# A change to a kernel

A Trainium2 kernel in raw Bass. Each change is traced through the code before it is run; then its result is given, and at the end why.

## The inputs

The reference program's inputs, by name, type and shape:

~~~text
x: float32 [32, 64, 256]
ctx_1024: float32 [32, 64, 128]
pos_1xS: int32 [1, 64]
mask_BxS2_bk0: bool [32, 64]
mask_BxS_ik0: int32 [32, 64]
L0_xattn_ln_q_g: float32 [256]
L0_xattn_ln_q_b: float32 [256]
L0_xattn_Wq: float32 [256, 1024]
L0_xattn_Wkv: float32 [128, 2048]
L0_xattn_Wo: float32 [1024, 256]
L0_xattn_attn_gate: float32 [1]
L0_xattn_ln_ff_g: float32 [256]
L0_xattn_ln_ff_b: float32 [256]
L0_xattn_W1: float32 [256, 1024]
L0_xattn_W2: float32 [1024, 256]
L0_xattn_ff_gate: float32 [1]
L1_xattn_W_mem: float32 [256, 128]
L1_xattn_W_gate: float32 [256, 512]
L1_xattn_b_gate: float32 [256]
L1_xattn_norm_w: float32 [256]
L2_xattn_ln_in_w: float32 [256]
L2_xattn_ln_post_attn_w: float32 [256]
L2_xattn_ln_post_cross_w: float32 [256]
L2_xattn_v_qkv: float32 [256, 768]
L2_xattn_l_qkv: float32 [256, 768]
L2_xattn_v_dense: float32 [256, 256]
L2_xattn_l_dense: float32 [256, 256]
L2_xattn_cq_w: float32 [256, 128]
L2_xattn_ckv_w: float32 [128, 256]
L2_xattn_cdense_w: float32 [128, 256]
L2_xattn_v_gate: float32 [256, 688]
L2_xattn_v_up: float32 [256, 688]
L2_xattn_v_down: float32 [688, 256]
L2_xattn_l_gate: float32 [256, 688]
L2_xattn_l_up: float32 [256, 688]
L2_xattn_l_down: float32 [688, 256]
L3_xattn_ln_q_g: float32 [256]
L3_xattn_ln_q_b: float32 [256]
L3_xattn_Wq: float32 [256, 1024]
L3_xattn_Wkv: float32 [128, 2048]
L3_xattn_Wo: float32 [1024, 256]
L3_xattn_attn_gate: float32 [1]
L3_xattn_ln_ff_g: float32 [256]
L3_xattn_ln_ff_b: float32 [256]
L3_xattn_W1: float32 [256, 1024]
L3_xattn_W2: float32 [1024, 256]
L3_xattn_ff_gate: float32 [1]
~~~

## The kernel

This version passes the check below. Parts that the changes do not touch are left out, as marked.

~~~python
from contextlib import ExitStack
import numpy as np
import concourse.bass as bass
from concourse import mybir
ALU = mybir.AluOpType
ACT = mybir.ActivationFunctionType
AX = mybir.AxisListType
F32 = mybir.dt.float32
F32R = mybir.dt.float32r
BF16 = mybir.dt.bfloat16
I32 = mybir.dt.int32
U8 = mybir.dt.uint8
P = 128
BATCH = 32
SEQ = 64
TOK = BATCH * SEQ
D = 256
DC = D // P
CTX = 128
TILES = TOK // P
SORTED = TILES + 1
BT = 2
BLK = BT * P
NB = TOK // BLK
BB = BLK // SEQ
HEADS = 16
PAIRS = HEADS // 2
# ... lines 28 to 56 left out
    def __init__(self, core, name, banks, jobs):
        self.banks = banks
        self.full = [core.sem(f"{name}_full{b}") for b in banks]
        self.empty = [core.sem(f"{name}_empty{b}") for b in banks]
        self.at, fills, drains = {}, [0] * len(banks), [0] * len(banks)
        for n, (job, d) in enumerate(jobs):
            b = n % len(banks)
            self.at[job] = (b, fills[b], drains[b], d)
            fills[b] += 1
            drains[b] += d
        self.fills, self.drains = fills, drains
    def bank(self, job):
        return self.banks[self.at[job][0]]
    def full_of(self, job):
        return self.full[self.at[job][0]]
    def empty_of(self, job):
        return self.empty[self.at[job][0]]
    def filled(self, job, t):
        b, fills, _, _ = self.at[job]
        return t * self.fills[b] + fills + 1
# ... lines 77 to 79 left out
    def drained(self, job, t):
        b, _, drains, d = self.at[job]
        return t * self.drains[b] + drains + d
# ... lines 83 to 89 left out
def f32(part):
    return part.bitcast(F32)
# ... lines 92 to 94 left out
class Core:
    def __init__(self, nc, ctx, dram, out):
        self.nc, self.ctx, self.dram, self.out = nc, ctx, dram, out
        def sb(name, shape, dt=F32):
            return ctx.enter_context(nc.sbuf_tensor(name, shape, dt))
# ... lines 100 to 111 left out
        self.vm = sb("vm", [P, TILES + BT])
        self.not_vm = sb("not_vm", [P, TILES + BT])
        self.rope = sb("rope", [P, 32])
        self.rank = sb("rank", [P, TILES], I32)
        self.pick = sb("pick", [P, SORTED], I32)
# ... lines 117 to 130 left out
        self.low = -(-nc.sbuf_base // 64) * 64
        self.high = nc.sbuf_top // 64 * 64
        self.psum = ctx.enter_context(nc.psum_tensor("psum", [P, 8, 512], F32))
# ... lines 134 to 145 left out
    def sem(self, name):
        self.phase_sems.append(self.nc.alloc_semaphore(name=name))
        return self.phase_sems[-1]
# ... lines 149 to 162 left out
        at = [self.low_end[n]]
        def place(name, shape, dt=F32):
            size = int(np.prod(shape[1:])) * (2 if dt == BF16 else 4)
            size = -(-size // 64) * 64
            t = self.nc.alloc_sbuf_tensor_at(f"p{n}_{name}", shape, dt, offset=at[0])
            at[0] += size
            assert at[0] <= self.high_start[n], (n, name, at[0], self.high_start[n])
            return t
# ... lines 171 to 175 left out
class NextWeights:
    def __init__(self, core, n):
        self.core, self.n = core, n
        if n < len(WEIGHTS):
            self.landed = core.sem(f"w{n}_landed")
            self.high_done = core.sem(f"w{n}_high_done")
            self.low_done = core.sem(f"w{n}_low_done")
# ... lines 183 to 189 left out
    def split(self, pool, t, ready):
        if self.n >= len(WEIGHTS):
            return
        c = CHUNK[self.n]
        h, l = self.core.weights[self.n]
        at = bass.ds(t * c, c)
        raw = self.core.w_raw[:, 0:c]
        pool.wait_ge(self.landed, 16 * t + 16)
        pool.wait_ge(ready, 1)
        pool.tensor_copy(h[:, at], raw).then_inc(self.high_done, 1)
        pool.wait_ge(self.high_done, t + 1)
        pool.tensor_tensor(l[:, at], raw, f32(h[:, at]), ALU.subtract).then_inc(self.low_done, 1)
class Norm:
    def __init__(self, core, n, kind, eps, xn, ring, last_job, ready=None):
        self.core, self.kind, self.eps, self.xn, self.ring, self.last = core, kind, eps, xn, ring, last_job
        self.stats_done = core.sem(f"n{n}_stats")
        self.mean_done = core.sem(f"n{n}_mean")
        self.var_done = core.sem(f"n{n}_var")
        self.rstd_done = core.sem(f"n{n}_rstd")
        self.xn_done = core.sem(f"n{n}_xn")
        self.steps = 1 if kind == "layer" else 3
        self.outs = 2 * BT if kind == "experts" else BT
    def stats(self, dve, t, src=None):
        c = self.core
        for k in range(BT):
            row = c.x[:, bass.ds(t * BT + k, 1), :].squeeze(1) if src is None else src[:, k, :]
# ... lines 216 to 236 left out
    def normalise(self, dve, t):
# ... lines 238 to 241 left out
        for k in range(BT):
            row = c.x[:, bass.ds(t * BT + k, 1), :].squeeze(1)
# ... lines 244 to 252 left out
    def scale_rows(self, act, t):
# ... lines 254 to 257 left out
        for k in range(BT):
            row = c.x[:, bass.ds(t * BT + k, 1), :].squeeze(1)
            act.activation(self.xn[:, k, 0, :], row, ACT.Copy, scale=c.rstd[:, k:k + 1]).then_inc(self.xn_done, 1)
class Turned:
    def __init__(self, core, n, norm, ring, jobs, y, xh, xl, gain, shift):
        self.core, self.norm, self.ring, self.jobs = core, norm, ring, jobs
        self.y, self.xh, self.xl, self.gain, self.shift = y, xh, xl, gain, shift
        self.high_done = core.sem(f"t{n}_high")
        self.split_done = core.sem(f"t{n}_split")
# ... lines 267 to 269 left out
        for j, job in enumerate(self.jobs):
# ... lines 271 to 280 left out
        for j, job in enumerate(self.jobs):
# ... lines 282 to 290 left out
    def high(self, act, t):
        n = len(self.jobs)
        for j, job in enumerate(self.jobs):
            part = slice(j * DC, (j + 1) * DC)
            act.wait_ge(self.ring.empty_of(job), self.ring.drained(job, t))
            act.activation(self.xh[:, part, :], self.y[:, part, :], ACT.Copy).then_inc(self.high_done, 1)
    def low(self, eng, t):
        n = len(self.jobs)
        for j, job in enumerate(self.jobs):
            part = slice(j * DC, (j + 1) * DC)
            eng.wait_ge(self.high_done, n * t + j + 1)
            eng.tensor_tensor(self.xl[:, part, :], self.y[:, part, :], f32(self.xh[:, part, :]), ALU.subtract)\
               .then_inc(self.split_done, 1)
    def split(self, dve, t):
        n = len(self.jobs)
        for j, job in enumerate(self.jobs):
            part = slice(j * DC, (j + 1) * DC)
            dve.wait_ge(self.ring.empty_of(job), self.ring.drained(job, t))
            dve.tensor_copy(self.xh[:, part, :], self.y[:, part, :]).then_inc(self.high_done, 1)
            dve.wait_ge(self.high_done, n * t + j + 1)
            dve.tensor_tensor(self.xl[:, part, :], self.y[:, part, :], f32(self.xh[:, part, :]), ALU.subtract)\
               .then_inc(self.split_done, 1)
# ... lines 313 to 315 left out
        for j, job in enumerate(self.jobs):
# ... lines 317 to 325 left out
        for j, job in enumerate(self.jobs):
# ... lines 327 to 340 left out
def keep_clock(pe, core, bank, n):
    for _ in range(n):
        pe.matmul(core.psum[:, bank, :], core.ident_b[:, :], wide(core.causal[:, :], 1, 8), start=True, stop=True)
class Softmax:
    def __init__(self, core, n, place, ring, read_job, banks=(0, 2)):
        self.core, self.ring, self.read_job, self.banks = core, ring, read_job, banks
        self.e = place("e", [P, BT, HEADS, SEQ])
        self.top = place("top", [P, BT, HEADS])
        self.total = place("total", [P, BT, HEADS])
        self.inverse = place("inverse", [P, BT, HEADS])
        self.scored = core.sem(f"s{n}_scored")
        self.top_done = core.sem(f"s{n}_top")
        self.less_done = core.sem(f"s{n}_less")
        self.exp_done = core.sem(f"s{n}_exp")
        self.total_done = core.sem(f"s{n}_total")
        self.inverse_done = core.sem(f"s{n}_inverse")
        self.ready = core.sem(f"s{n}_ready")
    def scores(self, k):
        at = self.banks[k]
        return self.core.psum[:, at:at + 2, :].rearrange("p b (h j) -> p (b h) j", j=SEQ)
    def less_top(self, dve, t, k):
        dve.wait_ge(self.scored, BT * t + k + 1)
        dve.tensor_reduce(self.top[:, k, :], self.scores(k), AX.X, ALU.max).then_inc(self.top_done, 1)
        dve.wait_ge(self.top_done, BT * t + k + 1)
        if not first(t):
            job = self.read_job[k]
            dve.wait_ge(self.ring.full_of(job), self.ring.filled(job, t - 1))
        dve.tensor_tensor(self.e[:, k], self.scores(k), wide(self.top[:, k, :], 2, SEQ), ALU.subtract)\
           .then_inc(self.less_done, 1)
    def exp(self, act, t, k):
        act.wait_ge(self.less_done, BT * t + k + 1)
        act.activation(self.e[:, k], self.e[:, k], ACT.Exp).then_inc(self.exp_done, 1)
    def sums(self, dve, t, k):
        dve.wait_ge(self.exp_done, BT * t + k + 1)
        dve.tensor_reduce(self.total[:, k, :], self.e[:, k], AX.X, ALU.add).then_inc(self.total_done, 1)
        dve.wait_ge(self.total_done, BT * t + k + 1)
        dve.reciprocal(self.inverse[:, k, :], self.total[:, k, :]).then_inc(self.inverse_done, 1)
    def divide(self, pool, t, k):
# ... lines 379 to 384 stand in the diff
        job = f"pt{k}{i}"
# ... lines 386 to 393 left out
        job = f"pt{k}{i}"
# ... lines 395 to 397 left out
def output_high(act, core, ring, job, dst, src, done, t):
    act.wait_ge(ring.full_of(job), ring.filled(job, t))
    act.activation(dst, src, ACT.Copy).then_inc(done, 1)
def output_low(dve, core, ring, job, dst, src, high, done, count, t):
    dve.wait_ge(done, count)
    dve.tensor_tensor(dst, src, f32(high), ALU.subtract).then_inc(ring.empty_of(job), 1)
# ... lines 404 to 406 left out
    for dst, src in zip(buf, (core.ctx_h, core.ctx_l)):
        dve.tensor_scalar(dst[:, :], f32(src[:, block_tokens(t)]), 1.0, None, ALU.mult).then_inc(sem, 1)
def setup(core):
    nc, dram = core.nc, core.dram
    place = core.placer(0)
    raw_ctx = place("raw_ctx", [P, TILES, CTX])
    mask8 = place("mask8", [P, TILES, SEQ // 4], I32)
    maskf = place("maskf", [P, TILES, SEQ])
    half_f = place("half_f", [P, P])
    types = place("types", [P, 2, TILES], I32)
    typef = place("typef", [P, 2, TILES])
# ... lines 418 to 429 stand in the diff
        return tables_sb[0:rows, a - KEPT:a - KEPT + n]
    loaded, tables, landed = core.sem("loaded"), core.sem("tables"), [core.sem(f"w0_landed{c}") for c in range(4)]
# ... lines 432 to 440 stand in the diff
    per = TILES // GROUPS
# ... lines 442 to 444 left out
    with nc.Block() as block:
# ... lines 446 to 457 left out
        def _(pool):
            pool.memset(mask8[:, :, :], 0).then_inc(blank, 1)
            pool.memset(half_f[:, :], 0.0).then_inc(blank, 1)
            pool.memset(core.x[:, TILES:TILES + BT, :], 0.0).then_inc(core.begun, 1)
            pool.memset(core.spare[:, :], 0.0).then_inc(zeroed, 1)
# ... lines 463 to 474 stand in the diff
            pool.tensor_tensor(core.hm4[:, :], core.col("hm8")[:, 0:4], core.col("hm8")[:, 4:8], ALU.add).then_inc(zeroed, 1)
            pool.tensor_tensor(core.hm8[:, :], core.col("hm16")[:, 0:8], core.col("hm16")[:, 8:16], ALU.add).then_inc(zeroed, 1)
            pool.tensor_copy(core.half_sel[:, :], half_f[:, :]).then_inc(zeroed, 1)
            pool.tensor_copy(maskf[:, :, :], mask8[:, :, :].bitcast(U8)).then_inc(mask_done, 1)
            pool.wait_ge(mask_done, 1)
            pool.memset(core.mask_row[:, TILES:TILES + BT, :], 0.0).then_inc(mask_done, 1)
            pool.tensor_scalar(core.mask_row[:, 0:TILES, :], maskf[:, :, :], -1.0, -MASKED, ALU.add, ALU.mult).then_inc(mask_done, 1)
# ... lines 482 to 484 left out
        def _(pe):
            pe.wait_ge(loaded, 16)
            pe.wait_ge(tables, 16 * 8)
            for g in range(GROUPS):
                for i in range(per):
                    done = pe.transpose(core.psum[:, g, i * P:(i + 1) * P], raw_ctx[:, g * per + i, :], core.col("ident"))
# ... lines 491 to 506 stand in the diff
            at, _ = COLS["batch_sel"]
            for rows in (slice(0, 2), slice(SEQ, SEQ + 2)):
# ... lines 509 to 522 left out
        def _(dve):
            n = 0
            def chained(ins):
                nonlocal n
                n += 1
                ins.then_inc(steps, 1)
                dve.wait_ge(steps, n)
            dve.wait_ge(tables, 16 * 8)
            chained(dve.tensor_copy(posf[:, 0, :], pos[:, :]))
            chained(dve.tensor_scalar(posf[:, 1, :], posf[:, 0, :], 0.0, float(SEQ), ALU.is_lt, ALU.mult))
            chained(dve.tensor_tensor(posf[:, 2, :], posf[:, 1, :], posf[:, 0, :], ALU.add))
            chained(dve.tensor_scalar(posf[:, 0, :], posf[:, 2, :], 0.0, float(SEQ - 1), ALU.max, ALU.min))
            dve.tensor_scalar(onehot[:, :], posf[:, 0, :], table("tcol", SEQ), None, ALU.is_equal).then_inc(rope_done, 1)
# ... lines 536 to 565 stand in the diff
                dve.tensor_tensor(l[:, part], raw_w[:, part], f32(h[:, part]), ALU.subtract).then_inc(kept, 1)
def gated_attention(core, n, gate):
    nc, psum = core.nc, core.psum
    place = core.placer(n)
# ... lines 570 to 580 left out
    pt = place("pt", [P, BT, PAIRS, P])
    oh = place("oh", [P, PAIRS, BLK], F32R)
    ol = place("ol", [P, PAIRS, BLK], F32R)
    ring_x = Ring(core, f"x{n}", (2,), [("xt", 1)])
# ... lines 585 to 588 left out
    ring2 = Ring(core, f"o{n}", (6, 7),
                 [(f"{w}{k}{i}", 1) for k in range(BT) for w in ("pt", "av") for i in range(2)])
# ... lines 591 to 594 left out
    turned = Turned(core, n, norm, ring_x, ["xt"], y, xh, xl, f"g{n}", f"b{n}")
    soft = Softmax(core, n, place, ring2, ["pt01", "pt11"], (0, 0))
    following = NextWeights(core, n + 1)
    copied, out_high, started, masked, passed, wo_high, wo_split, placed, cleared, gathered = (
        core.sem(f"{s}{n}") for s in ("copied", "out_high", "started", "masked", "passed", "wo_high", "wo_split", "placed", "cleared",
                                      "gathered"))
# ... lines 601 to 914 left out
    nc, psum = core.nc, core.psum
    place = core.placer(n)
# ... lines 917 to 924 left out
    ring = Ring(core, f"f{n}", tuple(range(6)), [("xt", 1)] + [(f"h{i}", 1) for i in range(4)] + [("w2", 1)])
# ... lines 926 to 928 left out
    turned = Turned(core, n, norm, ring, ["xt"], y, xh, xl, f"g{n}", f"b{n}")
    following = NextWeights(core, n + 1)
# ... lines 931 to 1037 left out
    nc, psum = core.nc, core.psum
    place = core.placer(n)
# ... lines 1040 to 1048 left out
    pt = place("pt", [P, BT, P])
# ... lines 1050 to 1052 left out
    ring2 = Ring(core, "m2_", (4, 5, 6, 7), [("pt", 1), ("ct", 1), ("cx", 1), ("gt", 1)])
# ... lines 1054 to 1056 left out
    following = NextWeights(core, n + 1)
    sems = ("copied", "rows_ready", "x_high", "x_split", "top_done", "exp_done", "total_done", "inverse_done", "prob_ready",
            "ct_high", "fused_done", "zeroed")
    (copied, rows_ready, x_high, x_split, top_done, exp_done, total_done, inverse_done, prob_ready,
     ct_high, fused_done, zeroed) = (core.sem(f"m_{s}") for s in sems)
# ... lines 1062 to 1128 left out
                    done = pe.transpose(psum[:, ring2.bank("pt"), tile(k)], prob[:, k, :, :], core.col("ident"))
# ... lines 1130 to 1288 left out
def add_experts(dve, core, ring, jobs, mixed, t):
    for k, job in enumerate(jobs):
        row = core.x[:, bass.ds(BT * t + k, 1), :].squeeze(1)
# ... lines 1292 to 1294 left out
    for k, job in enumerate(jobs):
        row = core.x[:, bass.ds(BT * t + k, 1), :].squeeze(1)
# ... lines 1297 to 1301 left out
def self_attention(core, n):
    nc, psum = core.nc, core.psum
    place = core.placer(n)
    XC = 2 * DC
    HD = D // HEADS
# ... lines 1307 to 1312 left out
    pt = place("pt", [P, BT, PAIRS, P])
    oh, ol = (place(s, [P, DC, BLK], F32R) for s in ("oh", "ol"))
    ring_x = Ring(core, "sx_", (0, 1), [("xv", 1), ("xo", 1)])
    ring1 = Ring(core, "s1_", (4, 5), [("qk0", 1), ("qk1", 1), ("rt0", 2), ("v0", 2), ("rt1", 2), ("v1", 2)])
    ring2 = Ring(core, "s2_", (6, 7),
                 [("pt00", 1), ("pt01", 1), ("av0", 1), ("pt10", 1), ("pt11", 1), ("av1", 1), ("d0", 1), ("d1", 1)])
# ... lines 1319 to 1321 left out
    turned = Halved(core, n, norm, ring_x, ["xv", "xo"], None, xh, xl, f"g{n}", None)
    soft = Softmax(core, n, place, ring2, ["pt01", "pt11"])
    following = NextWeights(core, n + 1)
# ... lines 1325 to 1330 stand in the diff
            sweep(sp, lambda: following.load(sp, 0), lambda u: following.load(sp, u), lambda: None)
        @block.gpsimd
        def _(pool):
            def rotate(t):
                for k in range(BT):
                    pool.wait_ge(ring1.empty_of(f"qk{k}"), ring1.drained(f"qk{k}", t))
                    pool.tensor_tensor(turned_qk[:, k, :], by_cos[:, k, :], by_sin[:, k, :], ALU.add).then_inc(rotated, 1)
            def late(t):
                rotate(t)
                norm.invert(pool, t + 1)
# ... lines 1341 to 1349 stand in the diff
        def _(pe):
# ... lines 1351 to 1406 left out
            def project_out(t, k):
                job = f"d{k}"
                pe.wait_ge(ring2.empty_of(f"av{k}"), ring2.drained(f"av{k}", t))
# ... lines 1410 to 1414 left out
            def turn_rows(t):
# ... lines 1416 to 1436 stand in the diff
                turn_probabilities(pe, core, soft, ring2, u - 1, 0)
                project_qk(u, 1)
# ... lines 1439 to 1448 left out
                for k in range(BT):
# ... lines 1450 to 1456 stand in the diff
                for k in range(BT):
# ... lines 1458 to 1513 left out
        def _(dve):
# ... lines 1515 to 1520 left out
            def rotate(t, k):
# ... lines 1522 to 1531 left out
                dve.tensor_tensor(sin[:, :, half:HD], src[:, :, 0:half], wide(core.rope[:, HD + half:2 * HD], 1, heads), ALU.mult)\
                   .then_inc(ring1.empty_of(job), 1)
            def outputs(t, k):
# ... lines 1535 to 1540 stand in the diff
                turned.low_of_bank(dve, 0)
                for k in range(BT):
                    rotate(0, k)
# ... lines 1544 to 1549 stand in the diff
                soft.less_top(dve, 0, 1)
                turned.low_of_bank(dve, 1)
                for k in range(BT):
                    soft.sums(dve, 0, k)
            def step(u):
                rotate(u, 0)
                norm.stats(dve, u + 1)
                outputs(u - 1, 0)
                rotate(u, 1)
# ... lines 1559 to 1565 left out
                soft.sums(dve, u, 0)
# ... lines 1567 to 1572 stand in the diff
            sweep(dve, head, step, tail)
def cross_attention(core, n):
    nc, psum = core.nc, core.psum
    place = core.placer(n)
    HD = P // HEADS
# ... lines 1578 to 1586 left out
    pt = place("pt", [P, BT, PAIRS, P])
    oh, ol = (place(s, [P, BLK], F32R) for s in ("oh", "ol"))
    ring_x = Ring(core, "cx_", (4,), [("xt", 1)])
    ring1 = Ring(core, "c1_", (5,), [("q", 1), ("v0", 2), ("v1", 2)])
    ring_k = Ring(core, "ck_", (4, 5), [("k0", 1), ("k1", 1)])
    ring2 = Ring(core, "c2_", (6, 7),
                 [("pt00", 1), ("pt01", 1), ("pt10", 1), ("pt11", 1), ("av0", 1), ("av1", 1), ("cd", 1)])
    cq = [w.rearrange("p (c m) -> p c m", c=DC) for w in core.weight(n, "cq")]
# ... lines 1595 to 1603 stand in the diff
        def _(sp):
            sweep(sp, lambda: following.load(sp, 0), lambda u: following.load(sp, u), lambda: None)
        @block.gpsimd
        def _(pool):
            def bring_context(t):
                if not first(t):
                    pool.wait_ge(ring1.full_of("v1"), ring1.filled("v1", t - 1))
                for dst, src in zip((ch_b, cl_b), (core.ctx_h, core.ctx_l)):
                    pool.tensor_copy(dst[:, :], f32(src[:, block_tokens(t)])).then_inc(copied, 1)
            def scatter(t):
                pool.wait_ge(ring2.empty_of("cd"), ring2.drained("cd", t))
# ... lines 1615 to 1636 stand in the diff
            def project_keys(t):
                for job, before, last in (("k0", ring_x, "xt"), ("k1", ring1, "v1")):
                    if not first(t):
                        pe.wait_ge(before.empty_of(last), before.drained(last, t if job == "k0" else t - 1))
# ... lines 1641 to 1669 left out
            def weigh(t, k):
                job = f"av{k}"
                for i in range(2):
# ... lines 1673 to 1688 stand in the diff
                done.then_inc(ring2.full_of("cd"), 1)
            def turn_rows(t):
                if first(t):
                    pe.wait_ge(ring_k.empty_of("k0"), ring_k.drained("k0", 0))
                else:
                    pe.wait_ge(ring_k.empty_of("k0"), ring_k.drained("k0", t - 1))
                turned.transpose(pe, t)
            def head():
# ... lines 1697 to 1707 left out
                keep_clock(pe, core, 7, 6)
# ... lines 1709 to 1723 stand in the diff
                weigh(u - 1, 1)
                project_values(u, 1)
                project_keys(u + 1)
# ... lines 1727 to 1733 stand in the diff
                    weigh(NB - 1, k)
                project_out(NB - 1)
            sweep(pe, head, step, tail)
        def keep_values(copy, b, t, k):
            job = f"v{k}"
            src = psum[64 * b:64 * b + 64, ring1.bank(job), 0:P].rearrange("p (a e s d) -> p a e s d", a=4, e=2, s=2)
            for s in range(2):
                dst = vals[64 * s:64 * s + 64, 2 * k + b, :, :].rearrange("p a (e w) -> p a e w", e=2)
                copy(job, ring1.filled(job, t) if s == 0 else None, dst[:, :, :, s * HD:(s + 1) * HD], src[:, :, :, s, :], s == 1)
        @block.scalar
        def _(act):
# ... lines 1745 to 1754 left out
            def spread_keys(t):
                act.wait_ge(ring_k.full_of("k0"), ring_k.filled("k0", t))
                src = psum[:, ring_k.bank("k0"), 0:BLK].rearrange("p (b j) -> p b j", b=BB)
                for h in range(SHARE):
# ... lines 1759 to 1765 stand in the diff
                turned.scale(act, 0)
                turned.high(act, 0)
                keep_queries(0)
                norm.scale_rows(act, 1)
                act.wait_ge(cleared, 1)
                keep_values(copy, 0, 0, 0)
                soft.exp(act, 0, 0)
                turned.scale(act, 1)
# ... lines 1774 to 1782 stand in the diff
                soft.exp(act, u, 0)
                keep_output(u - 1, 0)
                keep_values(copy, 0, u, 0)
                turned.scale(act, u + 1)
# ... lines 1787 to 1795 stand in the diff
                    keep_output(NB - 1, k)
            sweep(act, head, step, tail)
        @block.vector
        def _(dve):
# ... lines 1800 to 1805 left out
            def spread_keys(t):
                dve.wait_ge(ring_k.full_of("k1"), ring_k.filled("k1", t))
                src = psum[:, ring_k.bank("k1"), 0:BLK].rearrange("p (b j) -> p b j", b=BB)
# ... lines 1809 to 1816 stand in the diff
                dve.tensor_tensor(rows, psum[:, ring2.bank("cd"), :].rearrange("p (k d) -> p k d", k=BT), rows, ALU.add)\
                   .then_inc(ring2.empty_of("cd"), 1)
            def head():
                norm.stats(dve, 0)
                spread_keys(0)
                turned.low(dve, 0)
                norm.stats(dve, 1)
                dve.wait_ge(cleared, 1)
# ... lines 1825 to 1847 stand in the diff
                    outputs(NB - 1, k)
                residual(NB - 1)
            sweep(dve, head, step, tail)
def experts(core, n):
    nc, psum = core.nc, core.psum
    place = core.placer(n)
# ... lines 1854 to 1862 left out
    ring_x = Ring(core, "ex_", (0,), [("xt", 1)])
# ... lines 1864 to 1866 left out
    turned = Turned(core, n, norm, ring_x, ["xt"], None, xh, xl, f"g{n}", None)
    following = NextWeights(core, n + 1)
# ... lines 1869 to 1997 left out
                    done = dve.scalar_tensor_tensor(xl[:, t % 2, c, :], psum[:, ring_x.bank("xt"), c * BLK:(c + 1) * BLK],
                                                    core.col(f"g{n}")[:, c:c + 1], f32(xh[:, t % 2, c, :]), ALU.mult, ALU.subtract)
# ... lines 2000 to 2033 left out
        core = Core(nc, ctx, dram, out)
# ... lines 2035 to 2052 left out
def _pack(a):
# ... lines 2054 to 2078 left out
        at, n = COLS[name]
# ... lines 2080 to 2094 left out
    inv = (1.0 / 10000.0 ** (np.arange(0, 16, 2, dtype=np.float32) / 16)).astype(np.float32)
    ang = np.outer(np.arange(SEQ, dtype=np.float32), inv).astype(np.float32)
    at, _ = COLS["cossin"]
# ... lines 2098 to 2104 left out
    after = np.concatenate([types[:, 1:], np.zeros((BATCH, 1), types.dtype)], 1)
# ... lines 2106 to 2110 left out
def kernel(**inputs):
# ... lines 2112 to 2115 left out
    dram = {k: nc.dram_tensor(f"in_{k}", v.shape, mybir.dt.from_np(v.dtype), kind="ExternalInput").ap() for k, v in packed.items()}
# ... lines 2117 to 2120 left out
~~~

## The check

Each version is built for the chip and then run in the instruction-level simulator with its race detector on. The run must end, and the outputs must be finite and agree with the reference within bounds. A version can fail by a data race, a semaphore race, a deadlock, NaN or inf, wrong values, a read of memory that it has not written, or a refusal by the build. The simulator fills memory that was never written with NaN and refuses most reads of bytes that still belong to an earlier tile. The race detector takes semaphore waits and drains, with what follows from them, as order. Queue order serves between TensorE's matmuls and transposes, except in the row-tile case below; on another engine it does not order a compute instruction's write after an earlier compute instruction's read, whatever the distance. It also counts as data races, when nothing orders them, two engines on one PSUM bank and 32-partition quadrant, reads included; two matmuls from different row tiles of one tiling mode into one bank and quadrant; and two Pool instructions in which different Q7 cores both read or both write the same 16 partitions, the cores being counted from each operand's start partition. A wait on an engine's compute instruction covers its earlier compute instructions. Most reads of SBUF or PSUM bytes last written under another tensor's name are refused, padding included.

## Change 1, to the kernel above

~~~diff
--- before.py
+++ after.py
@@ -379,6 +379,31 @@
         pool.wait_ge(self.inverse_done, BT * t + k + 1)
         pool.tensor_tensor(self.e[:, k], self.e[:, k], wide(self.inverse[:, k, :], 2, SEQ), ALU.mult)\
             .then_inc(self.ready, 1)
+class Undivided(Softmax):
+    def __init__(self, core, n, place, ring, read_job, head_cols, banks=(0, 2)):
+        super().__init__(core, n, place, ring, read_job, banks)
+        self.inv, self.out = (place(s, [P, BT, head_cols]) for s in ("inv", "out"))
+        self.ready = self.exp_done
+        self.inv_done = core.sem(f"s{n}_inv")
+        self.out_high = core.sem(f"s{n}_out_high")
+        self.out_low = core.sem(f"s{n}_out_low")
+    def divide_output(self, dve, t, k, job, n):
+        at = self.core.psum[:, self.ring.bank(job), :]
+        dve.wait_ge(self.ring.full_of(job), self.ring.filled(job, t))
+        dve.wait_ge(self.out_low, BT * t + k + 1)
+        dve.reciprocal(self.inv[:, k, :], at[:, n:2 * n]).then_inc(self.inv_done, 1)
+        dve.wait_ge(self.inv_done, BT * t + k + 1)
+        dve.tensor_tensor(self.out[:, k, :], at[:, 0:n], self.inv[:, k, :], ALU.mult).then_inc(self.ring.empty_of(job), 1)
+    def high(self, act, t, k, job, dst):
+        act.wait_ge(self.ring.empty_of(job), self.ring.drained(job, t))
+        act.activation(dst, self.out[:, k, :], ACT.Copy).then_inc(self.out_high, 1)
+    def begin(self, pool):
+        pool.sem_inc(self.out_low, BT)
+    def low_ready(self, t, k):
+        return BT + BT * t + k + 1
+    def low(self, pool, t, k, dst, high):
+        pool.wait_ge(self.out_high, BT * t + k + 1)
+        pool.tensor_tensor(dst, self.out[:, k, :], f32(high), ALU.subtract).then_inc(self.out_low, 1)
 def turn_probabilities(pe, core, soft, ring, t, k):
     pe.wait_ge(soft.ready, BT * t + k + 1)
     for i in range(2):
@@ -418,12 +443,6 @@
     pos = place("pos", [SEQ, P], I32)
     posf = place("posf", [SEQ, 3, P])
     onehot = place("onehot", [SEQ, P])
-    row_i = place("row_i", [P, P], I32)
-    row, later, ones, is_v, is_o = (place(s, [P, P]) for s in ("row", "later", "ones", "is_v", "is_o"))
-    totals = place("totals", [P, 2, P])
-    thr, sel = (place(s, [P, SORTED]) for s in ("thr", "sel"))
-    count, base, base_rows = (place(s, [P, 1]) for s in ("count", "base", "base_rows"))
-    rank_v, rank_o = (place(s, [P, TILES]) for s in ("rank_v", "rank_o"))
     tables_sb = place("tables", [P, NCOLS - KEPT])
     def table(name, rows=P):
         a, n = COLS[name]
@@ -432,9 +451,8 @@
     x_landed = core.sem("x_landed")
     turned, kept = core.sem("ctx_turned"), core.sem("ctx_kept")
     w_high, ctx_high, steps, rope_done = core.sem("w0_high"), core.sem("ctx_high"), core.sem("setup_steps"), core.sem("rope_done")
-    tanh_done, zeroed = core.sem("tanh_done"), core.sem("pad_zeroed")
+    tanh_done, zeroed, sel_done = core.sem("tanh_done"), core.sem("pad_zeroed"), core.sem("sel_done")
     mask_done, pool_low, blank = core.sem("mask_done"), core.sem("w0_pool_low"), core.sem("blank")
-    rows_made, types_set, summed, total_kept, ranked = (core.sem(s) for s in ("rows_made", "types_set", "summed", "total_kept", "ranked"))
     n_chunks = len(landed)
     wc = (WCOLS[0] - W_ATT["wo"]) // n_chunks
     GROUPS = 4
@@ -463,12 +481,6 @@
             pool.memset(f32(core.ctx_pad), 0.0).then_inc(zeroed, 1)
             pool.memset(core.vm[:, TILES:TILES + BT], 0.0).then_inc(zeroed, 1)
             pool.memset(core.not_vm[:, TILES:TILES + BT], 0.0).then_inc(zeroed, 1)
-            pool.iota(row_i[:, :], [[1, P]], base=0, channel_multiplier=0).then_inc(rows_made, 1)
-            pool.memset(ones[:, :], 1.0).then_inc(rows_made, 1)
-            pool.memset(is_v[:, :], 0.0).then_inc(rows_made, 1)
-            pool.memset(is_o[:, :], 0.0).then_inc(rows_made, 1)
-            pool.wait_ge(rows_made, 4)
-            pool.tensor_copy(row[:, :], row_i[:, :]).then_inc(rows_made, 1)
             pool.wait_ge(tables, 16 * 8)
             pool.tensor_copy(core.ident_b[:, :], core.col("ident")).then_inc(zeroed, 1)
             pool.tensor_copy(core.causal[:, :], table("causal")).then_inc(zeroed, 1)
@@ -491,16 +503,6 @@
                 done.then_inc(turned, 1)
             pe.wait_ge(rope_done, 1)
             pe.matmul(core.psum[:, 4, 0:32], onehot[:, :], table("cossin", SEQ), start=True, stop=True).then_inc(turned, 1)
-            pe.wait_ge(types_set, 4)
-            for i, kind in enumerate((is_v, is_o)):
-                done = pe.matmul(core.psum[:, 5, i * P:(i + 1) * P], kind[:, :], ones[:, :], start=True, stop=True)
-            done.then_inc(summed, 1)
-            pe.wait_ge(total_kept, 1)
-            for i, kind in enumerate((is_v, is_o)):
-                at = slice(i * TILES, (i + 1) * TILES)
-                pe.matmul(core.psum[:, 6, at], later[:, :], kind[:, 0:TILES], start=True, stop=False)
-                pe.matmul(core.psum[:, 6, at], totals[:, i, :], later[:, 0:TILES], start=False, stop=True)
-            pe.matmul(core.psum[:, 6, 2 * TILES:2 * TILES + 1], totals[:, 0, :], ones[:, 0:1], start=True, stop=True).then_inc(summed, 1)
         @block.scalar
         def _(act):
             act.wait_ge(blank, 2)
@@ -536,30 +538,13 @@
             chained(dve.tensor_copy(typef[:, :, :], types[:, :, :]))
             chained(dve.tensor_scalar(typef[:, :, :], typef[:, :, :], 1.0, None, ALU.is_equal))
             chained(dve.tensor_tensor(core.vm[:, 0:TILES], typef[:, 0, :], typef[:, 1, :], ALU.mult))
-            chained(dve.tensor_scalar(core.not_vm[:, 0:TILES], core.vm[:, 0:TILES], -1.0, 1.0, ALU.mult, ALU.add))
-            dve.wait_ge(rows_made, 5)
-            dve.tensor_copy(is_v[:, 0:TILES], core.vm[:, 0:TILES]).then_inc(types_set, 1)
-            dve.tensor_copy(is_o[:, 0:TILES], core.not_vm[:, 0:TILES]).then_inc(types_set, 1)
-            dve.tensor_scalar(later[:, :], row[:, :], table("tcol"), None, ALU.is_gt).then_inc(types_set, 1)
-            dve.tensor_scalar(thr[:, :], row[:, 0:SORTED], float(P), None, ALU.mult).then_inc(types_set, 1)
+            dve.tensor_scalar(core.not_vm[:, 0:TILES], core.vm[:, 0:TILES], -1.0, 1.0, ALU.mult, ALU.add).then_inc(sel_done, 1)
             for g in range(GROUPS):
                 part = slice(g * per * P, (g + 1) * per * P)
                 dve.wait_ge(ctx_high, g + 1)
                 dve.tensor_tensor(core.ctx_l[:, part], core.psum[:, g, :], f32(core.ctx_h[:, part]), ALU.subtract).then_inc(kept, 1)
             dve.wait_ge(turned, GROUPS + 1)
             dve.tensor_copy(core.rope[:, :], core.psum[:, 4, 0:32]).then_inc(kept, 1)
-            dve.wait_ge(summed, 1)
-            dve.tensor_copy(totals[:, :, :], core.psum[:, 5, 0:2 * P]).then_inc(total_kept, 1)
-            dve.wait_ge(summed, 2)
-            chained(dve.tensor_copy(count[:, :], core.psum[:, 6, 2 * TILES:2 * TILES + 1]))
-            chained(dve.tensor_scalar(sel[:, :], thr[:, :], count[:, 0:1], None, ALU.is_lt))
-            dve.tensor_scalar(core.pick[:, :], sel[:, :], -1.0, 1.0, ALU.mult, ALU.add).then_inc(ranked, 1)
-            chained(dve.tensor_reduce(base[:, :], sel[:, :], AX.X, ALU.add))
-            chained(dve.tensor_scalar(base_rows[:, :], base[:, :], float(P), None, ALU.mult))
-            chained(dve.tensor_tensor(rank_v[:, :], core.psum[:, 6, 0:TILES], core.vm[:, 0:TILES], ALU.mult))
-            chained(dve.scalar_tensor_tensor(rank_o[:, :], core.psum[:, 6, TILES:2 * TILES], base_rows[:, 0:1], core.not_vm[:, 0:TILES],
-                                             ALU.add, ALU.mult))
-            dve.tensor_tensor(core.rank[:, :], rank_v[:, :], rank_o[:, :], ALU.add).then_inc(ranked, 1)
             for c in range(1, n_chunks):
                 part = slice(c * wc, (c + 1) * wc)
                 dve.wait_ge(w_high, c + 1)
@@ -1325,6 +1310,13 @@
     probs = lambda c, s: 4 * (s // 2) + 2 * c + s % 2
     rotated, out_high, cleared, mixed, passed = (core.sem(f"{s}{n}") for s in ("rotated", "out_high", "cleared", "mixed", "passed"))
     tile = lambda k: slice(k * P, (k + 1) * P)
+    row_i, at_i = place("row_i", [P, P], I32), place("at_i", [P, 1], I32)
+    row, later, ones, is_v, is_o = (place(s, [P, P]) for s in ("row", "later", "ones", "is_v", "is_o"))
+    at_f, count, base, base_rows = (place(s, [P, 1]) for s in ("at_f", "count", "base", "base_rows"))
+    totals = place("totals", [P, 2, P])
+    thr, sel = (place(s, [P, SORTED]) for s in ("thr", "sel"))
+    rank_v, rank_o = (place(s, [P, TILES]) for s in ("rank_v", "rank_o"))
+    rows_made, types_set, summed, total_kept, ranked = (core.sem(s) for s in ("rows_made", "types_set", "summed", "total_kept", "ranked"))
     with nc.Block() as block:
         @block.sync
         def _(sp):
@@ -1341,9 +1333,23 @@
                 following.split(pool, t, cleared)
                 soft.divide(pool, t, 0)
                 soft.divide(pool, t, 1)
+            def set_types():
+                pool.iota(row_i[:, :], [[1, P]], base=0, channel_multiplier=0).then_inc(rows_made, 1)
+                pool.iota(at_i[:, :], [[0, 1]], base=0, channel_multiplier=1).then_inc(rows_made, 1)
+                pool.memset(is_v[:, :], 0.0).then_inc(rows_made, 1)
+                pool.memset(is_o[:, :], 0.0).then_inc(rows_made, 1)
+                pool.memset(ones[:, :], 1.0).then_inc(types_set, 1)
+                pool.wait_ge(rows_made, 4)
+                pool.tensor_copy(row[:, :], row_i[:, :]).then_inc(rows_made, 1)
+                pool.tensor_copy(at_f[:, :], at_i[:, :]).then_inc(rows_made, 1)
+                pool.tensor_copy(is_v[:, 0:TILES], core.vm[:, 0:TILES]).then_inc(types_set, 1)
+                pool.tensor_copy(is_o[:, 0:TILES], core.not_vm[:, 0:TILES]).then_inc(types_set, 1)
+                pool.wait_ge(rows_made, 6)
+                pool.tensor_scalar(thr[:, :], row[:, 0:SORTED], float(P), None, ALU.mult).then_inc(types_set, 1)
             def head():
                 norm.invert(pool, 0)
                 pool.memset(vals[:, :, :, :, :], 0.0).then_inc(cleared, 1)
+                set_types()
                 late(0)
             sweep(pool, head, late, lambda: None)
         @block.tensor
@@ -1416,21 +1422,35 @@
                 if not first(t):
                     pe.wait_ge(soft.less_done, BT * t - BT + 1)
                 turned.transpose(pe, t)
+            def sum_types():
+                pe.wait_ge(types_set, 4)
+                for i, kind in enumerate((is_v, is_o)):
+                    done = pe.matmul(psum[:, 7, i * P:(i + 1) * P], kind[:, :], ones[:, :], start=True, stop=True)
+                done.then_inc(summed, 1)
+            def rank_types():
+                pe.wait_ge(total_kept, 2)
+                for i, kind in enumerate((is_v, is_o)):
+                    at = slice(i * TILES, (i + 1) * TILES)
+                    pe.matmul(psum[:, 3, at], later[:, :], kind[:, 0:TILES], start=True, stop=False)
+                    pe.matmul(psum[:, 3, at], totals[:, i, :], later[:, 0:TILES], start=False, stop=True)
+                pe.matmul(psum[:, 3, 2 * TILES:2 * TILES + 1], totals[:, 0, :], ones[:, 0:1], start=True, stop=True).then_inc(summed, 1)
             def head():
                 keep_clock(pe, core, 7, 12)
                 turn_rows(0)
                 keep_clock(pe, core, 7, 3)
                 for k in range(BT):
                     project_qk(0, k)
-                keep_clock(pe, core, 7, 6)
+                sum_types()
+                keep_clock(pe, core, 6, 4)
                 turn_qk(0, 0)
                 project_values(0, 0)
                 turn_qk(0, 1)
                 score(0, 0)
                 project_values(0, 1)
                 score(0, 1)
-                keep_clock(pe, core, 7, 6)
+                keep_clock(pe, core, 6, 6)
                 turn_rows(1)
+                pe.wait_ge(total_kept, 1)
                 keep_clock(pe, core, 7, 6)
             def step(u):
                 project_qk(u, 0)
@@ -1450,7 +1470,8 @@
                     project_out(u - 1, k)
             def tail():
                 pe.wait_ge(soft.less_done, BT * NB)
-                keep_clock(pe, core, 3, 14)
+                rank_types()
+                keep_clock(pe, core, 2, 10)
                 for k in range(BT):
                     turn_probabilities(pe, core, soft, ring2, NB - 1, k)
                     weigh(NB - 1, k)
@@ -1535,6 +1556,23 @@
                 output_low(dve, core, ring2, f"av{k}", ol[:, :, tile(k)],
                            psum[:, ring2.bank(f"av{k}"), 0:D].rearrange("p (c t) -> p c t", c=DC), oh[:, :, tile(k)], out_high,
                            BT * t + k + 1, t)
+            def rank_rows():
+                dve.wait_ge(summed, 2)
+                dve.wait_ge(types_set, 4)
+                dve.tensor_copy(count[:, :], psum[:, 3, 2 * TILES:2 * TILES + 1]).then_inc(ranked, 1)
+                dve.tensor_tensor(rank_v[:, :], psum[:, 3, 0:TILES], core.vm[:, 0:TILES], ALU.mult).then_inc(ranked, 1)
+                dve.wait_ge(ranked, 2)
+                dve.tensor_scalar(sel[:, :], thr[:, :], count[:, 0:1], None, ALU.is_lt).then_inc(ranked, 1)
+                dve.wait_ge(ranked, 3)
+                dve.tensor_scalar(core.pick[:, :], sel[:, :], -1.0, 1.0, ALU.mult, ALU.add).then_inc(ranked, 1)
+                dve.tensor_reduce(base[:, :], sel[:, :], AX.X, ALU.add).then_inc(ranked, 1)
+                dve.wait_ge(ranked, 5)
+                dve.tensor_scalar(base_rows[:, :], base[:, :], float(P), None, ALU.mult).then_inc(ranked, 1)
+                dve.wait_ge(ranked, 6)
+                dve.scalar_tensor_tensor(rank_o[:, :], psum[:, 3, TILES:2 * TILES], base_rows[:, 0:1], core.not_vm[:, 0:TILES],
+                                         ALU.add, ALU.mult).then_inc(ranked, 1)
+                dve.wait_ge(ranked, 7)
+                dve.tensor_tensor(core.rank[:, :], rank_v[:, :], rank_o[:, :], ALU.add).then_inc(ranked, 1)
             def head():
                 norm.stats(dve, 0)
                 norm.normalise(dve, 0)
@@ -1544,6 +1582,10 @@
                 norm.stats(dve, 1)
                 norm.normalise(dve, 1)
                 dve.wait_ge(cleared, 1)
+                dve.wait_ge(summed, 1)
+                dve.tensor_copy(totals[:, :, :], psum[:, 7, 0:2 * P]).then_inc(total_kept, 1)
+                dve.wait_ge(rows_made, 6)
+                dve.tensor_scalar(later[:, :], row[:, :], at_f[:, 0:1], None, ALU.is_gt).then_inc(total_kept, 1)
                 keep_values(copy, 1, 0, 0)
                 soft.less_top(dve, 0, 0)
                 keep_values(copy, 1, 0, 1)
@@ -1567,6 +1609,7 @@
                 add_experts(dve, core, ring2, ("d0", "d1"), mixed, u - 1)
                 soft.sums(dve, u, 1)
             def tail():
+                rank_rows()
                 for k in range(BT):
                     outputs(NB - 1, k)
                 add_experts(dve, core, ring2, ("d0", "d1"), mixed, NB - 1)
@@ -1595,9 +1638,10 @@
     ckv, cd = core.weight(n, "ckv"), core.weight(n, "cd")
     norm = Norm(core, n, "rms", "eps6", xn, ring_x, "xt")
     turned = Turned(core, n, norm, ring_x, ["xt"], y, xh, xl, f"g{n}", None)
-    soft = Softmax(core, n, place, ring2, ["pt01", "pt11"])
+    soft = Undivided(core, n, place, ring2, ["pt01", "pt11"], P)
+    per_head = place("per_head", [P, 2, 2, 2, HD])
     following = NextWeights(core, n + 1)
-    copied, out_high, cleared, passed = (core.sem(f"{s}{n}") for s in ("copied", "out_high", "cleared", "passed"))
+    copied, cleared, passed, selected = (core.sem(f"{s}{n}") for s in ("copied", "cleared", "passed", "selected"))
     tile = lambda k: slice(k * P, (k + 1) * P)
     with nc.Block() as block:
         @block.sync
@@ -1615,22 +1659,34 @@
                 for i in range(BT * t, BT * t + BT):
                     pool.indirect_dma_start(core.sorted_in[:, :], bass.IndirectOffsetOnAxis(ap=core.rank[:, i:i + 1], axis=0),
                                             core.x[:, i, :], None).then_inc(core.scattered, 16)
+            def low_outputs(t):
+                for k in range(BT):
+                    soft.low(pool, t, k, ol[:, tile(k)], oh[:, tile(k)])
             def late(t):
                 bring_context(t)
                 norm.invert(pool, t + 1)
-                following.split(pool, t, cleared)
+                if t:
+                    low_outputs(t - 1)
+                turned.low(pool, t + 1)
                 if t >= 2:
                     scatter(t - 2)
-                soft.divide(pool, t, 0)
-                soft.divide(pool, t, 1)
+                following.split(pool, t, cleared)
             def head():
                 norm.invert(pool, 0)
                 pool.memset(vals[:, :, :, :], 0.0).then_inc(cleared, 1)
+                pool.memset(per_head[:, :, :, :, :], 0.0).then_inc(selected, 1)
+                soft.begin(pool)
+                pool.wait_ge(selected, 1)
+                for e in range(2):
+                    for s in range(2):
+                        pool.memset(per_head[64 * s:64 * s + 64, e, e, s, :], 1.0).then_inc(selected, 1)
+                pool.wait_ge(selected, 5)
                 late(0)
             head()
             for t in range(1, NB):
                 late(t)
             scatter(NB - 2)
+            low_outputs(NB - 1)
             scatter(NB - 1)
         @block.tensor
         def _(pe):
@@ -1673,16 +1729,20 @@
                     pe.wait_ge(ring2.empty_of(f"pt{k}{i}"), ring2.drained(f"pt{k}{i}", t))
                 pe.wait_ge(ring1.empty_of(f"v{k}"), ring1.drained(f"v{k}", t))
                 pe_wait_free(pe, ring2, job, t)
+                pe.wait_ge(selected, 5)
                 for b in range(2):
                     for e in range(2):
                         for s in range(4):
                             done = pe.matmul(psum[32 * s:32 * s + 32, ring2.bank(job), b * SEQ:(b + 1) * SEQ],
                                              vals[:, 2 * k + b, s, 32 * e:32 * e + 32], pt[:, k, 2 * s + e, b * SEQ:(b + 1) * SEQ],
                                              start=e == 0, stop=e == 1)
+                for e in range(2):
+                    for s in range(4):
+                        done = pe.matmul(psum[32 * s:32 * s + 32, ring2.bank(job), P:2 * P], per_head[:, e, :, :, :],
+                                         pt[:, k, 2 * s + e, :], start=e == 0, stop=e == 1)
                 done.then_inc(ring2.full_of(job), 1)
             def project_out(t):
-                for k in range(BT):
-                    pe.wait_ge(ring2.empty_of(f"av{k}"), ring2.drained(f"av{k}", t))
+                pe.wait_ge(soft.out_low, soft.low_ready(t, BT - 1))
                 pe_wait_free(pe, ring2, "cd", t)
                 for k in range(BT):
                     done = three(pe, psum[:, ring2.bank("cd"), k * D:(k + 1) * D], [o[:, tile(k)] for o in (oh, ol)], cd, True, True)
@@ -1709,15 +1769,15 @@
                 project_keys(1)
             def step(u):
                 pe.wait_ge(soft.less_done, BT * u - BT + 1)
-                keep_clock(pe, core, 0, 8)
+                keep_clock(pe, core, 0, 4)
                 project_queries(u)
-                keep_clock(pe, core, 1, 3)
+                keep_clock(pe, core, 1, 2)
                 score(u, 0)
                 turn_probabilities(pe, core, soft, ring2, u - 1, 0)
                 score(u, 1)
                 turn_probabilities(pe, core, soft, ring2, u - 1, 1)
                 pe.wait_ge(ring_k.empty_of("k0"), ring_k.drained("k0", u))
-                keep_clock(pe, core, ring_x.bank("xt"), 4)
+                keep_clock(pe, core, ring_x.bank("xt"), 2)
                 weigh(u - 1, 0)
                 project_values(u, 0)
                 turn_rows(u + 1)
@@ -1727,7 +1787,7 @@
                 project_out(u - 1)
             def tail():
                 pe.wait_ge(soft.less_done, BT * NB)
-                keep_clock(pe, core, 3, 8)
+                keep_clock(pe, core, 3, 2)
                 for k in range(BT):
                     turn_probabilities(pe, core, soft, ring2, NB - 1, k)
                 for k in range(BT):
@@ -1759,7 +1819,7 @@
                     done = act.activation(keys[:, :, h, :], src, ACT.Copy, scale=core.hm8[:, h:h + 1])
                 done.then_inc(ring_k.empty_of("k0"), 1)
             def keep_output(t, k):
-                output_high(act, core, ring2, f"av{k}", oh[:, tile(k)], psum[:, ring2.bank(f"av{k}"), 0:P], out_high, t)
+                soft.high(act, t, k, f"av{k}", oh[:, tile(k)])
             def head():
                 spread_keys(0)
                 norm.scale_rows(act, 0)
@@ -1774,9 +1834,9 @@
                 turned.high(act, 1)
                 keep_values(copy, 0, 0, 1)
                 spread_keys(1)
-                soft.exp(act, 0, 1)
             def step(u):
                 keep_queries(u)
+                soft.exp(act, u - 1, 1)
                 keep_probabilities(act, core, ring2, pt, u - 1, 0)
                 norm.scale_rows(act, u + 1)
                 keep_probabilities(act, core, ring2, pt, u - 1, 1)
@@ -1787,9 +1847,9 @@
                 turned.high(act, u + 1)
                 keep_output(u - 1, 1)
                 keep_values(copy, 0, u, 1)
-                soft.exp(act, u, 1)
                 spread_keys(u + 1)
             def tail():
+                soft.exp(act, NB - 1, 1)
                 for k in range(BT):
                     keep_probabilities(act, core, ring2, pt, NB - 1, k)
                 for k in range(BT):
@@ -1809,8 +1869,7 @@
                 dve.tensor_tensor(keys[:, :, SHARE:, :], wide(src, 2, SPREAD - SHARE), wide(wide(core.hm8[:, SHARE:], 2, SEQ), 1, BB),
                                   ALU.mult).then_inc(ring_k.empty_of("k1"), 1)
             def outputs(t, k):
-                output_low(dve, core, ring2, f"av{k}", ol[:, tile(k)], psum[:, ring2.bank(f"av{k}"), 0:P], oh[:, tile(k)], out_high,
-                           BT * t + k + 1, t)
+                soft.divide_output(dve, t, k, f"av{k}", P)
             def residual(t):
                 rows = core.x[:, block_tiles(t), :]
                 dve.wait_ge(ring2.full_of("cd"), ring2.filled("cd", t))
@@ -1825,23 +1884,17 @@
                 soft.less_top(dve, 0, 0)
                 soft.less_top(dve, 0, 1)
                 keep_values(copy, 1, 0, 0)
-                soft.sums(dve, 0, 0)
-                turned.low(dve, 1)
                 keep_values(copy, 1, 0, 1)
                 spread_keys(1)
-                soft.sums(dve, 0, 1)
             def step(u):
                 norm.stats(dve, u + 1)
                 soft.less_top(dve, u, 0)
                 soft.less_top(dve, u, 1)
                 outputs(u - 1, 0)
                 keep_values(copy, 1, u, 0)
-                soft.sums(dve, u, 0)
                 outputs(u - 1, 1)
                 keep_values(copy, 1, u, 1)
-                turned.low(dve, u + 1)
                 spread_keys(u + 1)
-                soft.sums(dve, u, 1)
                 residual(u - 1)
             def tail():
                 for k in range(BT):
~~~

### Trace

1. The diff, hunk by hunk.
- `Undivided` adds `inv`, `out` and sems `inv_done`, `out_high`, `out_low`.
- Setup loses the ranking work: Pool iota/memsets, PE banks 5 and 6, the DVE chain and its buffers. `sel_done` appears.
- Self-attention gains those buffers, `set_types` (Pool), `sum_types` (bank 7), `rank_types` (bank 3), `rank_rows` and head copies (DVE). Clock matmuls move to banks 6 and 2.
- Cross-attention takes `Undivided`, `per_head`, `selected`. `divide`/`sums` go, and Pool takes `turned.low(t+1)` and the low outputs.
- Cross PE adds denominator matmuls at columns P:2P, and `project_out` waits on `out_low`. Clock counts shrink.
- Cross ACT moves `exp(u-1,1)` into the next step. DVE outputs divide.

2. Setup. The removed waits (`rows_made` 5, `summed`, `types_set`, `total_kept`) leave with all their increments. `kept`, `turned` and `zeroed` keep their counts. The last write of `not_vm` increments `sel_done`, which no printed line waits for. Its new reader is Pool in a later phase's Block. The boundary code is unprinted, but the other closing writes of setup, such as those to `kept`, cross the same boundary.

3. Self, Pool. Iota, iota and two memsets bring `rows_made` to 4, and `ones` makes `types_set` 1. After `wait_ge(rows_made, 4)` the copies to `row` and `at_f` make 6, and the `is_v`/`is_o` copies make `types_set` 3. After the wait for 6, `thr` makes 4. Every operand starts at partition 0, so each Q7 core keeps its own partitions. `[[0,1]]` with multiplier 1 yields the partition number, which replaces `tcol`. All is SBUF, legal for Pool.

4. Self head, PE and DVE. `sum_types` waits for 4 and writes bank 7, columns 0:256. Is bank 7 written while DVE copies `totals`? The clock matmuls between use bank 6, and `pe.wait_ge(total_kept, 1)` precedes `keep_clock(pe, core, 7, 6)`. Bank 6 has no ring job before step 1. `totals` and `later` are both on DVE's FIFO queue, so value 1 means `totals`. `later` waits for `rows_made` 6.

5. Could that head deadlock? DVE waits `summed` 1 after `normalise(1)`, which needs Pool's `invert(1)` in `late(0)`. Pool reaches it after `rotate(0)`, needing DVE's `rotate(0,k)`, which comes earlier on DVE. PE's wait on `types_set` needs only `set_types`, which precedes `late(0)`. No edge goes back.

6. Self tail. PE waits `less_done` BT*NB, so DVE has left banks 2 and 3. It then waits `total_kept` 2 and writes bank 3. Each accumulation pair finishes before the next `start=True` clears the bits, so sums survive. Then PE moves to bank 2 while DVE reads bank 3, a different bank. `rank_rows`: count and rank_v make 2, sel 3, pick and base 5, base_rows 6, rank_o 7, rank 8. Each dependent read waits until its producer is done; the Trainium skill warns of a same-engine read-after-write on VectorE with no wait ("VectorE: DVE Perf Modes"). Expressions match the removed ones.

7. `per_head` is [P,2,2,2,8]. The zero memset makes `selected` 1. Four memsets at partitions 0:64 or 64:128 follow a wait for 1 and finish at a wait for 5. At start 64, core 0 writes partitions 64-79, which core 4 wrote earlier. The wait for 1 covers that and the earlier `vals` memset, and the wait for 5 covers later full-width Pool work. PE also waits for 5.

8. Denominator meaning. For `e`, columns 16e+8s+d hold ones on partitions 64s:64s+64, the keys of half s. The rows written at 32*s4 match the head order of the value matmuls as `keep_values` lays halves down. The shape of `vals` is unprinted, but `start=e == 0, stop=e == 1` over 32 columns implies the same placement. The free size is 4*8=32, moving 128, bank columns 128:256. Each quadrant's groups run one after another, all with K=128, so one row tile. The clear affects bits, not the finished values at 0:P.

9. `out_low`. `begin` gives 2. `divide_output(0,0)` waits 1 and (0,1) waits 2. Lows of t=0 bring 3 and 4; `divide_output(1,0)` waits 3, that is low(0,0). `low_ready(0,1)`=4; last block gives 2+2(NB-1)+2. All increments are Pool's, and low(0,0) can only follow the initial increment through DVE and ACT, so no other increment can meet the first waits.

10. Reuse of `out`, `inv`, `oh`, `ol`. DVE rewrites `out`/`inv` at t+1 only after low(t), itself after ACT's high(t), after the multiply(t). ACT rewrites `oh` after empty(av,t+1): this follows low(t) and PE's av(t+1), queued after `project_out(t)`. The same chain covers `ol`. Reciprocal and multiply each have one PSUM input; the empty increment is on the second reader.

11. Softmax `e`: ACT exp writes, `ready` is `exp_done`, PE transposes, DVE rewrites after full(pt01/pt11). The removed sums and divide were the only other users. `exp(u-1,1)` after `keep_queries(u)`: PE issues `project_queries(u)` before waiting for it in `turn_probabilities(u-1,1)`, and the tail supplies NB-1. No cycle.

12. `turned.low` on Pool from t=1. Is `split_done` raceable, with DVE adding for t=0? ACT's `high(1)` follows `keep_queries(0)`, which waits for queries that needed the DVE low(0). So the increments are ordered. `xl` rewriting follows transpose(u+1), queued after project_queries(u). `scale` is partly unprinted, but PE waits for the split before the next transpose, so `y` is also ordered.

13. Pool's order in a middle trip, `late(u)`: context waits v1(u-1); invert waits the first DVE work of step u; lows(u-1) wait ACT `keep_output(u-1,1)`, which needs PE's weigh(u-1,1), before `project_out(u-1)`. Is `project_values(u,1)` blocked? Its context precedes the lows. `turned.low(u+1)` waits `high(u+1)`, independent of later Pool work. After the loop, scatter(NB-2), lows(NB-1), scatter(NB-1) follow residual order.

14. Growth is about 5 KiB in self and 2.3 KiB in cross per partition; the totals cannot be formed. `sem_inc` has no other printed use, and whether a 4-D stationary slice builds is unseen; nothing printed refuses either.

15. No fault was followed to a failure. The riskiest accesses are the half-partition Pool memsets, closed by the waits on `selected` 1 and 5, and the reuse of `out`, closed by `dve.wait_ge(self.out_low, BT * t + k + 1)`. The forecast is a pass, with space and a builder rule as remaining doubt.

Verdict before the run: it passes the check (chance of passing: 77 in 100).

### Result

The version passed the check. It also gave the right result on a Trainium2 chip.

## Why change 1 passed

A near version failed with a data race:

~~~text
PsumBankConflict: PSUM bank conflict (core 0): PE WRITE(psum) and the earlier DVE READ(psum) both use PSUM bank 7, partitions 0-31, and nothing orders them: the earlier instruction is DVE instruction #517 and engine PE is only synchronized with DVE instructions through #514.
Prior Instruction I-3397 : DVE TensorCopy wait:S[summed]>=1 out=[dt.float32@p3_totals_2587_set:[[256, 128], [1, 256]]] in=[dt.float32@psum_set+3584:[[4096, 128], [1, 256]]]  update:S[total_kept]++1
[cut]
~~~

From that version to this one:

~~~diff
--- before.py
+++ after.py
@@ -1441,5 +1441,6 @@
                 for k in range(BT):
                     project_qk(0, k)
-                keep_clock(pe, core, 7, 6)
+                sum_types()
+                keep_clock(pe, core, 6, 4)
                 turn_qk(0, 0)
                 project_values(0, 0)
@@ -1448,7 +1449,8 @@
                 project_values(0, 1)
                 score(0, 1)
+                keep_clock(pe, core, 6, 6)
+                turn_rows(1)
+                pe.wait_ge(total_kept, 1)
                 keep_clock(pe, core, 7, 6)
-                turn_rows(1)
-                sum_types()
             def step(u):
                 project_qk(u, 0)
@@ -1581,4 +1583,8 @@
                 norm.normalise(dve, 1)
                 dve.wait_ge(cleared, 1)
+                dve.wait_ge(summed, 1)
+                dve.tensor_copy(totals[:, :, :], psum[:, 7, 0:2 * P]).then_inc(total_kept, 1)
+                dve.wait_ge(rows_made, 6)
+                dve.tensor_scalar(later[:, :], row[:, :], at_f[:, 0:1], None, ALU.is_gt).then_inc(total_kept, 1)
                 keep_values(copy, 1, 0, 0)
                 soft.less_top(dve, 0, 0)
@@ -1588,8 +1594,4 @@
                 for k in range(BT):
                     soft.sums(dve, 0, k)
-                dve.wait_ge(summed, 1)
-                dve.tensor_copy(totals[:, :, :], psum[:, 7, 0:2 * P]).then_inc(total_kept, 1)
-                dve.wait_ge(rows_made, 6)
-                dve.tensor_scalar(later[:, :], row[:, :], at_f[:, 0:1], None, ALU.is_gt).then_inc(total_kept, 1)
             def step(u):
                 rotate(u, 0)
~~~

The most exposed place is PSUM bank 7, which self-attention's `ring2` also uses. `sum_types()` writes columns 0:256 and DVE copies them to `totals`. Any later PE write to bank 7 must follow that read, even at other columns.

In the near version `sum_types()` and the copy both closed their heads. PE then entered `step(1)` with no wait on `total_kept`. The message shows the result: a PE write to bank 7, partitions 0-31, against DVE #517, `wait:S[summed]>=1`, with PE synchronized only through #514. The PE instruction is not named. Likely it is a transpose in `turn_probabilities(pe, core, soft, ring2, u - 1, 0)`: for k=0 `soft.ready` follows only `soft.sums(dve, 0, 0)`, ahead of the copy.

Here `sum_types()` stands earlier, the next clock matmuls use bank 6, and `pe.wait_ge(total_kept, 1)` precedes `keep_clock(pe, core, 7, 6)` and every later bank-7 job. The copy is the first `total_kept` increment on DVE's queue, so value 1 means it has finished. Its move to just after `dve.wait_ge(cleared, 1)` puts it ahead of the score work.

The deciding rule, one bank and 32-partition quadrant for two engines only in order, comes from the check, the message and the Trainium skill's PSUM page, which calls a collision a hardware error.

The trace in hindsight. The forecast was right. Step 4 decided it: it asked whether bank 7 is written while DVE copies `totals`, and closed that with `pe.wait_ge(total_kept, 1)`. Step 5 showed that the earlier placement closes no cycle.

The recount agrees: `rows_made` 6, `types_set` 4, `ranked` 8, `out_low` 2 then 4 for `low_ready(0,1)`, and growth of 4800 and 2304 bytes.

Step 2 rested on the unprinted boundary between Blocks, and steps 8 and 12 partly on unprinted lines. The result settles step 14's doubts about space, `sem_inc` and the stationary slice. Step 15 ranked the half-partition memsets and `out` above bank 7, though the near run shows bank 7 was where this change had broken.

To carry over. When a one-off matmul result is placed in a bank that a ring or clock matmuls use later, find the wait that holds the next PE write to that bank until the other engine's read has finished. Waits on other results that the reading engine produced earlier do not cover it.
